# A change to a kernel

A Trainium2 kernel in raw Bass. Each change is traced through the code before it is run; then its result is given, and at the end why.

## The inputs

From the reference program:

~~~python
kernel_name = 'mk_gnn_ffn_d2_gnn_r32_17fb08'
~~~

The reference program's inputs, by name, type and shape:

~~~text
x: float32 [3125, 256]
src: int32 [50000]
dst: int32 [50000]
edge_type_64: int32 [50000]
L0_gnn_W: float32 [256, 256]
L0_gnn_a_src: float32 [8, 32]
L0_gnn_a_dst: float32 [8, 32]
L0_gnn_bias: float32 [256]
L0_ffn_Wr: float32 [256, 8]
L0_ffn_br: float32 [8]
L0_ffn_W1: float32 [8, 256, 512]
L0_ffn_b1: float32 [8, 512]
L0_ffn_W2: float32 [8, 512, 256]
L0_ffn_b2: float32 [8, 256]
L0_ffn_gamma: float32 [256]
L0_ffn_beta: float32 [256]
L1_gnn_query_emb: float32 [256]
L1_gnn_Wq: float32 [256, 256]
L1_gnn_bq: float32 [256]
L1_gnn_Wk: float32 [256, 256]
L1_gnn_bk: float32 [256]
L1_gnn_Wv: float32 [256, 256]
L1_gnn_bv: float32 [256]
L1_gnn_rel_w: float32 [64, 64]
L1_gnn_Wo: float32 [256, 256]
L1_gnn_bo: float32 [256]
L1_gnn_gamma: float32 [256]
L1_gnn_beta: float32 [256]
L1_ffn_router_w: float32 [32, 256]
L1_ffn_router_b: float32 [32]
L1_ffn_W1: float32 [32, 256, 64]
L1_ffn_b1: float32 [32, 64]
L1_ffn_W2: float32 [32, 64, 256]
L1_ffn_b2: float32 [32, 256]
~~~

## The kernel

This version passes the check below. Parts that the changes do not touch are left out, as marked.

~~~python
from contextlib import ExitStack
import numpy as np
import concourse.bass as bass
from concourse import mybir
F32 = mybir.dt.float32
BF16 = mybir.dt.bfloat16
I32 = mybir.dt.int32
U32 = mybir.dt.uint32
ALU = mybir.AluOpType
ACT = mybir.ActivationFunctionType
AX_X = mybir.AxisListType.X
P = 128
N = 3125
E = 50000
D = 256
# ... lines 16 to 23 left out
BATCH = 16
# ... lines 25 to 28 left out
BANK = 512
# ... lines 30 to 38 left out
LONG = 2 * BATCH
# ... lines 40 to 42 left out
class Chain:
    def __init__(self, eng, sem, count=0):
        self.eng, self.sem, self.count, self.at = eng, sem, count, None
    def enter(self, i, per, trips, first=0):
        self.entered, self.per, self.trips = self.count, per, trips
        self.at = None if isinstance(i, int) else self.count + (i * per if not first else i * per - first * per)
# ... lines 49 to 54 left out
    def inc(self, ins):
        ins.then_inc(self.sem, 1)
        self.count += 1
    def wait(self):
        self.eng.wait_ge(self.sem, self.value())
    def link(self, ins):
        self.inc(ins)
# ... lines 62 to 66 left out
def wait(eng, sem, value):
    if not isinstance(value, int) or value > 0:
        eng.wait_ge(sem, value)
# ... lines 70 to 78 left out
def allocate(ctx, nc, k):
    def dram(name, shape, dt):
        return nc.dram_tensor(name, shape, dt).ap()
    def sb(name, shape, dt=F32):
        return ctx.enter_context(nc.sbuf_tensor(name, shape, dt))
# ... lines 84 to 103 left out
    k.ident = sb("ident", [P, P])
# ... lines 105 to 122 left out
class Norm:
    def __init__(self, ctx, nc, k, name, turn=0, turns=1):
        self.stats = ctx.enter_context(nc.sbuf_tensor(name + "_stats", [P, UNR, 6], F32))
        self.mv = ctx.enter_context(nc.sbuf_tensor(name + "_mv", [P, UNR, 2], F32))
# ... lines 127 to 129 left out
        self.before, self.turns = k.ln_rounds + turn + 1, turns
# ... lines 131 to 134 left out
    def on_vector(self, v, c, i, x_of):
# ... lines 136 to 140 left out
        for j in range(UNR):
            ins = v.bn_aggr(self.mv[:, j, :], self.stats[:, j, :])
            if j < UNR - 1:
                c.inc(ins)
        ins.then_inc(self.var_ready, 1)
# ... lines 146 to 152 left out
def prepare_and_project(nc, k, a):
    with ExitStack() as ctx:
        def sb(name, shape, dt=F32):
            return ctx.enter_context(nc.sbuf_tensor(name, shape, dt))
        def ps(name, shape):
            return ctx.enter_context(nc.psum_tensor(name, shape, F32))
        def sem(name):
            return ctx.enter_context(nc.semaphore(name))
# ... lines 161 to 201 left out
        ps_t = [ps(f"ps0_t{i}", [P, BANK])[:, 0:D].rearrange("p (c n) -> p c n", c=DC) for i in range(2)]
# ... lines 203 to 229 left out
        def _(v):
# ... lines 231 to 315 left out
            def split_destinations(first, last):
                v.wait_ge(h_ready, last)
                at = slice(first, last)
# ... lines 319 to 339 left out
        def _(pool):
# ... lines 341 to 349 left out
            pool.memset(k.ident[:, :], 0.0).then_inc(ready, 1)
# ... lines 351 to 361 left out
            pool.affine_select(out=k.ident[:, :], in_=k.ident[:, :], compare_op=ALU.not_equal, fill=1.0,
# ... lines 363 to 400 left out
        def _(act):
            def turn(w):
                act.wait_ge(turned, w + 1)
                wait(act, mm_done, w + 1 - UNR)
                act.copy(xt[:, w % UNR, :, :], ps_t[w % 2]).then_inc(xt_ready, 1)
# ... lines 406 to 424 left out
        def _(pe):
# ... lines 426 to 431 left out
            for c in range(DC):
                for dc in range(DC):
                    mm = pe.transpose(ps_w[:, dc, c * P:(c + 1) * P], w0[:, c, dc * P:(dc + 1) * P], k.ident[:, :])
# ... lines 435 to 441 left out
            pe.transpose(ps_b[:, 32:32 + H0], k.hselT8[:, :], k.ident[0:H0, 0:H0])
            pe.transpose(ps_b[:, 48:48 + H1], k.hselT4[:, :], k.ident[0:H1, 0:H1]).then_inc(pe_done, 1)
# ... lines 444 to 450 left out
            def turn(w):
                pe.wait_ge(normed, w + 1)
                wait(pe, xt_ready, w - 1)
                for c in range(DC):
                    mm = pe.transpose(ps_t[w % 2][:, c, :], xn[:, w % XN, c * P:(c + 1) * P], k.ident[:, :])
# ... lines 456 to 462 left out
            def columns():
                pe.wait_ge(k.dve_steps, marks["rows"])
                for sc in range(SC):
                    pe.transpose(ps_a[:, sc * SP:(sc + 1) * SP], rel[:, sc, :], k.ident[0:SP, 0:SP])
                for sc in range(SC):
                    mm = pe.transpose(ps_b[:, sc * SP:(sc + 1) * SP], rows_f[:, sc, 1, :], k.ident[0:SP, 0:SP])
# ... lines 469 to 543 left out
GROUP = 4
GROUPS = BATCH // GROUP
BATCHES = STEPS // BATCH
QP = 2
PAIRS = BATCH // QP
def edges_first(nc, k, a, ctx, accs):
    H, F, PH = H0, F0, BATCH * H0
    n = "e0_"
    def sb(name, shape, dt=F32):
        return ctx.enter_context(nc.sbuf_tensor(n + name, shape, dt))
    def ps(name, shape):
        return ctx.enter_context(nc.psum_tensor(n + name, shape, F32))
    def sem(name):
        return ctx.enter_context(nc.semaphore(n + name))
    R = 3
    two = range(2)
# ... lines 560 to 566 left out
    sc2 = sb("scores2", [P, BATCH, H])
# ... lines 568 to 587 left out
    ps_t = ps("turned", [P, BANK])
    A = 2 * P
    ps_tip = ps_t[0:H, A:A + 2 * BATCH]
    ps_ctx = ps_t[0:PH, A + 2 * BATCH:A + 4 * BATCH]
    ps_fac = ps_t[:, A + 4 * BATCH:A + 4 * BATCH + H]
# ... lines 593 to 599 left out
    scored = sem("scored")
# ... lines 601 to 618 left out
    kept = [sem(f"one_hots_kept{j}") for j in two]
# ... lines 620 to 673 left out
    def _(v):
        c = k.chain_on(v)
        def scores(m):
# ... lines 677 to 679 left out
            c.link(v.tensor_reduce(sc[:, :, :], look.rearrange("p s j h -> p s h j"), AX_X, ALU.add))
            c.link(v.tensor_tensor(sc[:, :, :], sc[:, :, :], g[b][:, :, D:D + H], ALU.add))
            v.scalar_tensor_tensor(out=sc2[:, :, :], in0=sc[:, :, :], scalar=0.2, in1=sc[:, :, :],
                                   op0=ALU.mult, op1=ALU.max).then_inc(scored, 1)
        def scans(b, ini_f, ini_b):
            c.inc(v.tensor_tensor_scan(fwd[:, :], cut[b][:, 0:P], ps_t[0:PH, 0:P], ini_f, ALU.add, ALU.max))
            c.link(v.tensor_tensor_scan(bwd[:, ::-1], cut[b][:, P:0:-1], ps_t[0:PH, P - 1::-1], ini_b,
# ... lines 687 to 707 left out
        def factors(m):
            v.wait_ge(factor_ready, m + 1)
            v.scalar_tensor_tensor(out=diag[:, :], in0=k.ident[0:H, 0:H], scalar=factor[:, 0:1],
                                   in1=k.ident[0:H, 0:H], op0=ALU.mult, op1=ALU.subtract).then_inc(ctx_ready, 1)
        def differences(m, w=None, adds=()):
# ... lines 713 to 718 left out
            c.inc(v.tensor_reduce(ini[:, :], ini2[:, :, :], AX_X, ALU.add))
# ... lines 720 to 724 left out
            v.tensor_tensor(diff[:, :], ps_t[0:PH, 0:P], fwd[:, :], ALU.subtract).then_inc(diff_ready, 1)
        def rescale(m, w):
            wait(v, added, m * BATCH)
            for acc in accs:
# ... lines 729 to 732 left out
                c.inc(v.scalar_tensor_tensor(out=vals, in0=fac[:, :].unsqueeze(2).to_broadcast([P, H, F]), scalar=1.0,
                                             in1=vals, op0=ALU.add, op1=ALU.mult))
            c.wait()
        def hot(m, q):
# ... lines 737 to 739 left out
            ins = v.tensor_tensor(of_dst[q][:, :, :], k.iota_row[:, :].unsqueeze(1).to_broadcast([P, GROUP, P]),
                                  k.rel_col[:, at:at + GROUP].unsqueeze(2).to_broadcast([P, GROUP, P]), ALU.is_equal)
            if q in BY_ACT:
                ins.then_inc(hot_ready, 1)
        def values(m, q, half):
# ... lines 745 to 747 left out
            steps = slice(lo, lo + GROUP // 2)
            vals = g[m % R][:, steps, 0:D].rearrange("p s (h f) -> p s h f", h=H)
            pr = ps_p.rearrange("p (s h) -> p s h", h=H)[:, steps, :]
            ins = v.tensor_tensor(vals, vals, pr.unsqueeze(3).to_broadcast([P, GROUP // 2, H, F]), ALU.mult)
            if half:
                ins.then_inc(hot_ready, 1)
# ... lines 754 to 760 left out
        def add_bias(r):
            at = slice(r * UNR, (r + 1) * UNR)
# ... lines 763 to 811 left out
    def _(act):
        def masks(m):
# ... lines 814 to 817 left out
            act.activation(to_dst[m % R][:, :], rel[m % R][:, :], ACT.Abs, scale=-1.0, bias=k.iota_col[:, 0:1]
                           ).then_inc(distances, 1)
            act.wait_ge(distances, m + 1)
            act.activation(to_dst[m % R][:, :], to_dst[m % R][:, :], ACT.Relu, scale=-1.0, bias=k.ones[:, 0:1]
                           ).then_inc(masks_ready, 1)
        def values(m, steps):
            for s in steps:
                row = g[m % R][:, s, :]
                for h in range(H):
                    x = row[:, h * F:(h + 1) * F]
                    ins = act.activation(x, x, ACT.Copy, scale=row[:, D + h:D + h + 1])
            if steps[-1] == BATCH - 1:
                ins.then_inc(msg_ready, 1)
# ... lines 831 to 853 left out
    def _(pe):
        load_windows = windows(pe, "pe_w")
        def look_up(m, w, steps):
            if m >= BATCHES:
                return
            if steps[0] == 0:
                pe.wait_ge(masks_ready, m + 1)
                wait(pe, scored, m)
# ... lines 862 to 866 left out
        def turn_scores(m):
            pe.wait_ge(scored, m + 1)
            wait(pe, prob_in_rows, m)
            pe.transpose(ps_t[:, 0:P], sc2[:, :, :].rearrange("p s h -> p (s h)"), k.ident[:, :]
# ... lines 871 to 879 left out
        def turn_probabilities(m):
            pe.wait_ge(prob_ready, m + 1)
            pe.transpose(ps_p, prob[:, :], k.ident[:, :]).then_inc(prob_turned, 1)
# ... lines 883 to 899 left out
            turn_scores(m + 1)
            sums(m, range(0, 2))
            turn_tips(m + 1)
            sums(m, range(2, 5))
            w = load_windows(m + 2) if m + 2 < BATCHES else None
            sums(m, range(5, 6))
            for s in range(6, 14):
                sums(m, range(s, s + 1))
                if s == 7:
                    turn_context(m + 1)
                look_up(m + 2, w, range(2 * (s - 6), 2 * (s - 6) + 2))
            turn_probabilities(m + 1)
            sums(m, range(14, BATCH))
        pe.wait_ge(prob_in_rows, BATCHES)
        sums(LAST_BATCH, range(BATCH))
def edges_second(nc, k, ctx, acc):
    H, F = H1, F1
    LOTS2 = STEPS // LONG
    PAIRS2 = LONG // QP
    CHUNK = 8
    CHUNKS = STEPS // CHUNK
    CHUNK_PAIRS = CHUNK // QP
    FIRST_SUM = 12
    plo = D - H
    n = "e1_"
    def sb(name, shape, dt=F32):
        return ctx.enter_context(nc.sbuf_tensor(n + name, shape, dt))
    def ps(name, shape):
        return ctx.enter_context(nc.psum_tensor(n + name, shape, F32))
    def sem(name):
        return ctx.enter_context(nc.semaphore(n + name))
    two = range(2)
    OWN, SPARE = 40, 12
    SLOTS2 = OWN + SPARE
    own = sb("rows", [P, OWN, R1])
    spare = k.x[:, :, :].rearrange("p w d -> p (w d)")[:, 0:SPARE * R1].rearrange("p (s r) -> p s r", r=R1)
    SHIFT = (OWN - (STEPS - SLOTS2)) % SLOTS2
    ROWS_SEMS = 11
    def rows_at(t, count):
        r = (t + SHIFT) % SLOTS2
        assert r + count <= OWN or OWN <= r and r + count <= SLOTS2
        return own[:, r:r + count, :] if r < OWN else spare[:, r - OWN:r - OWN + count, :]
    def pair_at(t):
        pair = t // QP
        return pair % ROWS_SEMS, 16 * QP * (pair // ROWS_SEMS + 1)
    def pieces(m):
        cuts = [s for s in range(QP, LONG, QP) if (m * LONG + s + SHIFT) % SLOTS2 in (0, OWN)]
        return list(zip([0] + cuts, cuts + [LONG]))
    to_dst = [sb(f"to_dst{b}", [P, CHUNK * P], BF16) for b in two]
    to_typ = [sb(f"to_typ{b}", [P, CHUNK * P], BF16) for b in two]
    typ_no = sb("typ_no", [P, 1])
    cut = [sb(f"cut{b}", [P, P + 4]) for b in two]
    of_dst = [sb(f"of_dst{q}", [P, GROUP, P]) for q in range(GROUPS)]
    sc2 = sb("scores2", [P, LONG, H])
    fwd = sb("fwd", [P, P])
    bwd = sb("bwd", [P, P])
    diff = sb("diff", [P, P])
    prob = sb("prob", [P, P])
    tip = sb("tip", [P, 2, LONG])
    run = sb("run", [H, STEPS + 1])
    back = sb("back", [H, LONG + 1])
    ctxt = sb("ctxt", [H, 2, LONG])
    new_max = sb("new_max", [H, 1])
    fall = sb("fall", [H, 1])
    factor = sb("factor", [H, 1])
    diag = sb("diag", [H, H])
    node0 = [sb(f"node0_{b}", [H, P]) for b in two]
    ini2 = sb("ini2", [P, 2, LONG])
    ini = sb("ini", [P, 2])
    fac = sb("fac", [P, H])
    MW = H + D
    NB = 3
    FAC = MW + 4
    bank = [ps(f"sum{b}", [P, BANK]) for b in range(NB)]
    psm = [b[:, 0:MW] for b in bank]
    NS = 3
    taken = [sb(f"taken{j}", [P, MW]) for j in range(NS)]
    LAST_LOT = STEPS - LONG
    TAIL = LAST_LOT - 10
    by_pool = [t for t in range(TAIL) if t % BATCH in (3, 7, 13)]
    pool_no = {t: j for j, t in enumerate(by_pool)}
    message_of = {t: "act" for t in range(STEPS)}
    for t in range(TAIL, LAST_LOT):
        message_of[t] = "pool" if t % 2 else "act"
    for t in range(LAST_LOT, STEPS):
        message_of[t] = "pool" if t % 8 else "act"
    message_no = {}
    for who in ("act", "pool"):
        for j, t in enumerate(u for u in range(STEPS) if message_of[u] == who):
            message_no[t] = j + 1
    with_relation = {}
    contexts_made = {}
    ps_t = ps("turned", [P, BANK])
    A = 2 * P
    ps_tip = ps_t[0:H, A:A + 2 * LONG]
    ps_ctx = ps_t[:, A + 2 * LONG:A + 4 * LONG]
    ps_q = [ps(f"query{b}", [P, QP, D]) for b in two]
    ps_r = [ps(f"relation{b}", [P, BANK])[:, 0:QP * F].rearrange("p (s f) -> p s f", f=F) for b in two]
    labels_in = [sem(f"labels_in{b}") for b in two]
    cut_in = sem("cut_in")
    hot_in = [sem(f"hot_in{q}") for q in range(GROUPS)]
    rows_in = [sem(f"rows_in{j}") for j in range(ROWS_SEMS)]
    x_back, all_back = k.loads_in, k.expect_loads(1)
# ... lines 1003 to 1009 stand in the diff
    by_head = sem("by_head")
    by_vector = sem("by_vector")
    factor_ready = sem("factor_ready")
    diff_ready = sem("diff_ready")
    prob_ready = sem("prob_ready")
    prob_in_rows = sem("prob_in_rows")
    msg_ready = {"act": sem("msg_ready"), "pool": sem("msg_by_pool")}
    summed = sem("summed")
    copied = sem("copied")
    added = sem("added")
    def labels_of(h):
        loads = sum(1 if u % 2 else 4 if u * CHUNK % LONG == 0 else 3 for u in range(h % 2, h + 1, 2))
        return labels_in[h % 2], 16 * loads
    block = ctx.enter_context(nc.Block())
    def windows(eng, name):
        sets = []
        def load(first, count):
            regs = [eng.alloc_register(f"{n}{name}{len(sets)}_{j}") for j in range(count)]
            sets.append(regs)
            eng.load(regs, k.win_row[0:1, first:first + count])
            return [eng.snap(r, donate=True, min_val=0, max_val=WIN - 1) for r in regs]
        return load
    def message_by_tensor(eng, t):
        row = rows_at(t, 1)[:, 0, :]
        vals = row[:, D:2 * D].rearrange("p (h f) -> p h f", h=H)
        return eng.tensor_tensor(vals, vals, row[:, plo:plo + H].unsqueeze(2).to_broadcast([P, H, F]), ALU.mult)
    @block.sync
    def _(sp):
        def load_labels(h):
            b = h % 2
            sp.dma_start(to_dst[b][:, :], k.step_to[:, h * CHUNK * P:(h + 1) * CHUNK * P]).then_inc(labels_in[b], 16)
            if b:
                return
            for half in two:
                steps = slice((h + half) * CHUNK, (h + half + 1) * CHUNK)
                sp.dma_start(to_typ[h // 2 % 2][half * F:(half + 1) * F, :],
                             k.step_typ[steps, :].rearrange("s e -> (s e)").partition_broadcast(F)
                             ).then_inc(labels_in[b], 16)
            m = h * CHUNK // LONG
            if h * CHUNK % LONG == 0:
                wait(sp, summed, m * LONG - 2 * LONG)
                sp.dma_start(node0[m % 2][:, :], k.step_of[0, m * LONG, :].partition_broadcast(H)
                             ).then_inc(labels_in[b], 16)
        def load_hots(g):
            wait(sp, summed, (g - GROUPS + 1) * GROUP)
            sp.dma_start(of_dst[g % GROUPS][:, :, :], k.step_of[:, g * GROUP:(g + 1) * GROUP, :]
                         ).then_inc(hot_in[g % GROUPS], 16)
        def load_cut(m):
            b = m % 2
            sp.dma_start(cut[b][:, :], k.step_cut4[m * LONG:(m + 1) * LONG, :, :].rearrange("s h e -> (s h) e")
                         ).then_inc(cut_in, 16)
        for h in two:
            load_labels(h)
        for m in two:
# ... lines 1064 to 1066 left out
        def slot_of_labels(h):
            return (h - 1) * CHUNK_PAIRS - PAIRS2 - 2
        def slot_of_hots(g):
            return ((g - GROUPS + 1) * GROUP + FIRST_SUM - 2) // QP
# ... lines 1071 to 1086 left out
        sp.dma_start(k.x[:, :, :], k.x_rows[:, :].rearrange("(w p) d -> p w d", p=P)).then_inc(x_back, 16)
        sp.wait_ge(x_back, all_back)
    @block.gpsimd
    def _(pool):
        load_windows = windows(pool, "pool_win")
        def gather_row(t):
            at, count = pair_at(t)
            if t % QP == 0 and count > 16 * QP:
                pool.wait_ge(rows_in[at], count - 16 * QP)
            pool.indirect_dma_start(out=rows_at(t, 1)[:, 0, :], out_offset=None, in_=k.kv_rows[:, :],
                                    in_offset=bass.IndirectOffsetOnAxis(ap=k.src_col[:, t:t + 1], axis=0)
                                    ).then_inc(rows_in[at], 16)
        for t in range(SLOTS2):
            gather_row(t)
        for t in range(STEPS - SLOTS2):
            if t % 8 == 0:
                w = load_windows(t, 8)
            if t in pool_no:
                j = pool_no[t]
                pool.wait_ge(copied, j + 1)
                pool.wait_ge(added, t)
                pool.tensor_tensor(acc[:, w[t % 8], :], acc[:, w[t % 8], :], taken[j % NS][:, :], ALU.add
                                   ).then_inc(added, 1)
            pool.wait_ge(summed, t + 1)
            gather_row(t + SLOTS2)
        for t in range(STEPS - SLOTS2, STEPS):
            if t % 8 == 0 or t == STEPS - SLOTS2:
                w = load_windows(t // 8 * 8, 8)
            if t in pool_no:
                j = pool_no[t]
                pool.wait_ge(copied, j + 1)
                pool.wait_ge(added, t)
                pool.tensor_tensor(acc[:, w[t % 8], :], acc[:, w[t % 8], :], taken[j % NS][:, :], ALU.add
                                   ).then_inc(added, 1)
            if message_of[t] == "pool":
                pool.wait_ge(prob_in_rows, t // LONG + 1)
                message_by_tensor(pool, t).then_inc(msg_ready["pool"], 1)
    @block.vector
    def _(v):
        c = k.chain_on(v)
        load_windows = windows(v, "dve_win")
        def masks(h):
            v.wait_ge(*labels_of(h))
            typ = to_typ[h // 2 % 2]
            v.tensor_scalar(typ[:, :], typ[:, :], typ_no[:, 0:1], None, ALU.is_equal).then_inc(masks_ready, 1)
        def score_add(m, q):
            t = m * LONG + q * QP
            keys = rows_at(t, QP)[:, :, 0:D].rearrange("p s (h f) -> p s h f", h=H)
            at, count = pair_at(t)
            v.wait_ge(related, m * PAIRS2 + (q + 1))
# ... lines 1137 to 1153 stand in the diff
            c.inc(v.tensor_tensor_scan(bwd[:, ::-1], cut[b][:, P:0:-1], ps_t[:, P - 1::-1], ini_b, ALU.add, ALU.max))
            return c.count
        def ends_of_steps(m, made):
            v.wait_ge(k.dve_steps, made)
            v.tensor_scalar(tip[:, 0, :], k.mask4[:, :], fwd[:, P - 1:P], None, ALU.mult)
            v.tensor_scalar(tip[:, 1, :], k.mask4[:, :], bwd[:, 0:1], None, ALU.mult).then_inc(tips, 1)
        def across_steps(m):
            lo = m * LONG
            v.wait_ge(by_head, 2 * m + 1)
            c.inc(v.tensor_tensor_scan(run[:, lo + 1:lo + LONG + 1], k.joined[0:H, 1, lo:lo + LONG],
                                       ps_tip[:, 0:LONG], run[:, lo:lo + 1], ALU.add, ALU.max))
            c.inc(v.tensor_tensor_scan(back[:, LONG - 1::-1], k.joined[0:H, 2, lo:lo + LONG][:, ::-1],
                                       ps_tip[:, 2 * LONG - 1:LONG - 1:-1], NEG, ALU.add, ALU.max))
            return c.count
        def context_rows(m, made):
            lo = m * LONG
            v.wait_ge(k.dve_steps, made)
            c.inc(v.tensor_tensor(ctxt[:, 0, :], run[:, lo:lo + LONG], k.joined[0:H, 0, lo:lo + LONG], ALU.add))
            c.inc(v.tensor_tensor(ctxt[:, 1, :], back[:, 1:LONG + 1], k.joined[0:H, 0, lo + 1:lo + LONG + 1], ALU.add))
            contexts_made[m] = c.count
        def newest_maximum(m):
            v.wait_ge(k.dve_steps, contexts_made[m])
            c.inc(v.tensor_tensor(new_max[:, :], back[:, 0:1], ctxt[:, 0, 0:1], ALU.max))
            return c.count
        def fall_of_maximum(m, made):
            v.wait_ge(k.dve_steps, made)
            v.tensor_scalar(fall[:, :], ctxt[:, 0, 0:1], new_max[:, 0:1], -80.0, ALU.subtract, ALU.max
                            ).then_inc(by_vector, 1)
        def factors(m):
            v.wait_ge(factor_ready, m)
            v.scalar_tensor_tensor(out=diag[:, :], in0=k.ident[0:H, 0:H], scalar=factor[:, 0:1],
                                   in1=k.ident[0:H, 0:H], op0=ALU.mult, op1=ALU.subtract).then_inc(by_vector, 1)
        def contexts(m):
            v.wait_ge(by_head, 2 * m + 2)
            c.inc(v.tensor_tensor(ini2[:, :, :], ps_ctx.rearrange("p (j s) -> p j s", j=2),
                                  k.mask4[:, :].unsqueeze(1).to_broadcast([P, 2, LONG]), ALU.mult))
            return c.count
        def reduce_contexts(made):
            v.wait_ge(k.dve_steps, made)
            c.inc(v.tensor_reduce(ini[:, :], ini2[:, :, :], AX_X, ALU.add))
            return c.count
        def maxima(made):
            v.wait_ge(k.dve_steps, made)
            c.inc(v.tensor_tensor(fwd[:, :], fwd[:, :], bwd[:, :], ALU.max))
            return c.count
        def differences(made):
            v.wait_ge(k.dve_steps, made)
            v.tensor_tensor(diff[:, :], ps_t[:, 0:P], fwd[:, :], ALU.subtract).then_inc(diff_ready, 1)
        def rescale(m, w):
            wait(v, added, m * LONG)
            sums = acc[:, w, 0:H]
            vals = acc[:, w, H:MW].rearrange("p (h f) -> p h f", h=H)
            c.inc(v.scalar_tensor_tensor(out=sums, in0=fac[:, :], scalar=1.0, in1=sums, op0=ALU.add, op1=ALU.mult))
            c.inc(v.scalar_tensor_tensor(out=vals, in0=fac[:, :].unsqueeze(2).to_broadcast([P, H, F]), scalar=1.0,
                                         in1=vals, op0=ALU.add, op1=ALU.mult))
            c.wait()
        def add(t, w):
            if t < 0 or t in pool_no:
                return
            v.wait_ge(summed, t + 1)
            if t % LONG == LONG - 2 and t + 2 < STEPS:
                c.inc(v.tensor_copy(fac[:, :], bank[t % NB][:, FAC:FAC + H]))
            wait(v, added, t)
            v.tensor_tensor(acc[:, w[t % 8], :], acc[:, w[t % 8], :], psm[t % NB], ALU.add).then_inc(added, 1)
        c.link(v.memset(run[:, 0:1], NEG))
        c.link(v.memset(back[:, :], NEG))
        c.inc(v.memset(acc[:, :, :], 0.0))
        c.link(v.tensor_scalar(typ_no[:, :], k.iota_col[:, 0:1], float(F), -float(F), ALU.is_ge, ALU.mult))
        c.link(v.tensor_tensor(typ_no[:, :], typ_no[:, :], k.iota_col[:, 0:1], ALU.add))
        masks(0)
# ... lines 1224 to 1233 stand in the diff
            for q in range(PAIRS2):
                first = m * LONG + 2 * q - FIRST_SUM
                if more:
                    score_add(m + 1, q)
                if q == 1:
                    v.wait_ge(transposed, 2 * m + 1)
                    v.wait_ge(cut_in, 16 * max(m + 1, 2))
                    made = scans(m, NEG, NEG)
                elif q == 2:
                    made = across_steps(m)
                elif q == 3:
# ... lines 1245 to 1254 stand in the diff
                    context_rows(m, made)
                elif q == 3:
                    made = reduce_contexts(made)
# ... lines 1258 to 1265 stand in the diff
                    made = newest_maximum(m)
                elif q == 3:
                    v.wait_ge(k.dve_steps, made)
                    made = scans(m, ini[:, 0:1], ini[:, 1:2])
                if first == m * LONG and m:
                    v.wait_ge(k.dve_steps, c.count)
                    rescale(m, w[0])
                add(first, w)
                if q == 2 and m:
# ... lines 1275 to 1280 stand in the diff
        for t in range(STEPS - FIRST_SUM, STEPS):
            if t % 8 == 0:
                w = load_windows(t, 8)
            add(t, w)
    @block.scalar
    def _(act):
        def message(t):
            if message_of[t] != "act":
                return
            row = rows_at(t, 1)[:, 0, :]
            for h in range(H):
                x = row[:, D + h * F:D + (h + 1) * F]
                ins = act.activation(x, x, ACT.Copy, scale=row[:, plo + h:plo + h + 1])
            ins.then_inc(msg_ready["act"], 1)
        def fall_factor(m):
            act.wait_ge(by_vector, 2 * m - 1)
            act.activation(factor[:, :], fall[:, :], ACT.Exp).then_inc(factor_ready, 1)
        def probabilities(m):
            act.wait_ge(diff_ready, m + 1)
            act.activation(prob[:, :], diff[:, :], ACT.Exp).then_inc(prob_ready, 1)
            if m:
                take(m * LONG - NB)
            act.wait_ge(transposed, 2 * m + 2)
            turned = ps_t[:, P:2 * P].rearrange("p (s h) -> p s h", h=H)
            for lo, hi in pieces(m):
                t = m * LONG + lo
                ins = act.copy(rows_at(t, hi - lo)[:, :, plo:plo + H], turned[:, lo:hi, :])
            ins.then_inc(prob_in_rows, 1)
        def take(t):
            if t not in pool_no:
                return
            j = pool_no[t]
            act.wait_ge(summed, t + 1)
            if j >= NS:
                act.wait_ge(added, by_pool[j - NS] + 1)
            act.copy(taken[j % NS][:, :], psm[t % NB]).then_inc(copied, 1)
        for m in range(LOTS2):
            probabilities(m)
            act.wait_ge(prob_in_rows, m + 1)
            for s in range(LONG):
                t = m * LONG + s
                message(t)
                if s > NB:
                    take(t - NB)
            if m + 1 < LOTS2:
                fall_factor(m + 1)
    @block.tensor
    def _(pe):
        load_windows = windows(pe, "pe_win")
        def look(m, q):
            h, pair = m * LONG // CHUNK + q // CHUNK_PAIRS, m * PAIRS2 + q
            typ = slice(h % 2 * F, (h % 2 + 1) * F)
            if q % CHUNK_PAIRS == 0:
                pe.wait_ge(masks_ready, h // 2 + 1)
                pe.wait_ge(*labels_of(h))
            w = load_windows(m * LONG + q * QP, QP)
            if pair >= 2:
                pe.wait_ge(k.dve_steps, with_relation[pair - 2])
            for t in range(QP):
                s = q % CHUNK_PAIRS * QP + t
                for j in range(3):
# ... lines 1342 to 1348 stand in the diff
                    mm = pe.matmul(ps_q[q % 2][:, t, :], to_dst[h % 2][:, s * P:(s + 1) * P],
                                   k.by_dst[:, w[t], j, :], start=(j == 0), stop=(j == 2))
            mm.then_inc(looked, 1)
        def turn_scores(m):
            pe.wait_ge(scored, (m + 1) * PAIRS2)
            wait(pe, prob_in_rows, m)
            pe.transpose(ps_t[:, 0:P], sc2[:, :, :].rearrange("p s h -> p (s h)"), k.ident[:, :]
                         ).then_inc(transposed, 1)
        def turn_tips(m):
            pe.wait_ge(tips, m + 1)
            pe.matmul(ps_tip, k.hsel4[:, :], tip[:, :, :].rearrange("p j s -> p (j s)"), start=True, stop=True
                      ).then_inc(by_head, 1)
        def turn_context(m):
            pe.wait_ge(k.dve_steps, contexts_made[m])
            pe.matmul(ps_ctx, k.hselT4[:, :], ctxt[:, :, :].rearrange("h j s -> h (j s)"), start=True, stop=True
                      ).then_inc(by_head, 1)
        def turn_probabilities(m):
            pe.wait_ge(prob_ready, m + 1)
            pe.transpose(ps_t[:, P:2 * P], prob[:, :], k.ident[:, :]).then_inc(transposed, 1)
        def add_up(t):
            if t < 0:
                return
            m, s = t // LONG, t % LONG
            q = s // GROUP
            if s % GROUP == 0:
                g = t // GROUP
                pe.wait_ge(hot_in[g % GROUPS], 16 * (g // GROUPS + 1))
            if t >= NB and t - NB in pool_no:
                pe.wait_ge(copied, pool_no[t - NB] + 1)
            elif t >= NB:
                pe.wait_ge(added, t - NB + 1)
            if s == LONG - 2 and m + 1 < LOTS2:
                pe.wait_ge(by_vector, 2 * (m + 1))
                pe.matmul(bank[t % NB][:, FAC:FAC + H], node0[(m + 1) % 2][:, :], diag[:, :], start=True, stop=True)
            pe.wait_ge(msg_ready[message_of[t]], message_no[t])
            pe.matmul(psm[t % NB], of_dst[q % GROUPS][:, s % GROUP, :], rows_at(t, 1)[:, 0, plo:R1],
                      start=True, stop=True).then_inc(summed, 1)
        for q in range(PAIRS2):
            look(0, q)
        look(1, 0)
        for m in range(LOTS2):
            for q in range(PAIRS2):
                first = m * LONG + 2 * q - FIRST_SUM
                if q + 1 < PAIRS2:
                    if m + 1 < LOTS2:
                        look(m + 1, q + 1)
                elif m + 2 < LOTS2:
                    look(m + 2, 0)
                if q == 4:
                    turn_probabilities(m)
                add_up(first)
                add_up(first + 1)
                if q == 0:
                    turn_scores(m)
                elif q == 1:
                    turn_tips(m)
                elif q == 2:
                    turn_context(m)
        for t in range(STEPS - FIRST_SUM, STEPS):
            add_up(t)
def mix_first(nc, k, a):
    with ExitStack() as ctx:
        def sb(name, shape, dt=F32):
            return ctx.enter_context(nc.sbuf_tensor(name, shape, dt))
        def sem(name):
            return ctx.enter_context(nc.semaphore(name))
        two = range(2)
        inv = [sb(f"inv0_{b}", [P, UNR, H0]) for b in two]
        xn = [sb(f"xn1_{b}", [P, UNR, D]) for b in two]
        stats = [sb(f"ln1_stats{b}", [P, UNR, 6]) for b in two]
        std = [sb(f"ln1_std{b}", [P, UNR]) for b in two]
        shift = [sb(f"ln1_shift{b}", [P, UNR]) for b in two]
        TB = 4
        ps_t = [ctx.enter_context(nc.psum_tensor(f"ps1_t{i}", [P, BANK], F32)) for i in range(TB)]
# ... lines 1423 to 1435 left out
        def _(v):
            c = k.chain_on(v)
            def scale_of(r):
                at = slice(r * UNR, (r + 1) * UNR)
                v.wait_ge(k.ln_std, ln + r + 1)
                c.inc(v.reciprocal(k.rstd[:, at], std[r % 2][:, :]))
            def shift_of(r):
                at = slice(r * UNR, (r + 1) * UNR)
# ... lines 1444 to 1446 left out
            for r in range(WROUNDS):
                b, at = r % 2, slice(r * UNR, (r + 1) * UNR)
# ... lines 1449 to 1469 left out
                for j in range(UNR):
                    ins = v.bn_aggr(k.mv1[:, r * UNR + j, :], stats[b][:, j, :])
                    if j < UNR - 1:
                        c.inc(ins)
                ins.then_inc(k.ln_var, 1)
# ... lines 1475 to 1481 left out
        def _(act):
            def apply(r, j):
                w = r * UNR + j
                act.activation(xn[r % 2][:, j, :], k.x[:, w, :], ACT.Identity, scale=k.rstd[:, w:w + 1],
                               bias=shift[r % 2][:, j:j + 1]).then_inc(normed, 1)
            def take(r, j):
                w = r * UNR + j
                act.wait_ge(turned, w + 1)
                act.copy(k.xt[:, :, w * P:(w + 1) * P], ps_t[w % TB][:, 0:D].rearrange("p (c n) -> p c n", c=DC)
# ... lines 1491 to 1504 left out
        def _(pe):
            for w in range(WIN):
# ... lines 1507 to 1513 left out
                for dc in range(DC):
                    mm = pe.transpose(ps_t[w % TB][:, dc * P:(dc + 1) * P], of[:, dc * P:(dc + 1) * P], k.ident[:, :])
# ... lines 1516 to 1520 left out
def route_first(nc, k, a):
    with ExitStack() as ctx:
        def sb(name, shape, dt=F32):
            return ctx.enter_context(nc.sbuf_tensor(name, shape, dt))
        def sem(name):
            return ctx.enter_context(nc.semaphore(name))
# ... lines 1527 to 1532 left out
        ps = ctx.enter_context(nc.psum_tensor("ps_route", [P, BANK], F32))
# ... lines 1534 to 1541 left out
        def _(v):
            c = k.chain_on(v)
            sent = [0]
            def softmax(x, n, out):
                c.link(v.tensor_reduce(one[:, 0:1], x, AX_X, ALU.max))
# ... lines 1547 to 1549 left out
                c.link(v.tensor_reduce(one[:, 1:2], ex[:, 0:n], AX_X, ALU.add))
# ... lines 1551 to 1602 left out
def feed_first(nc, k, a):
    with ExitStack() as ctx:
        def sb(name, shape, dt=F32):
            return ctx.enter_context(nc.sbuf_tensor(name, shape, dt))
        def sem(name):
            return ctx.enter_context(nc.semaphore(name))
# ... lines 1609 to 1712 left out
        def _(v):
# ... lines 1714 to 1718 left out
            def statistics(stats, mv_of, x_of):
# ... lines 1720 to 1722 left out
                for j in range(UNR):
                    ins = v.bn_aggr(mv_of[:, j, :], stats[:, j, :])
                    if j < UNR - 1:
                        c.inc(ins)
                ins.then_inc(k.ln_var, 1)
# ... lines 1728 to 1741 left out
            for i in range(WROUNDS):
# ... lines 1743 to 1774 left out
                at = slice(i * UNR, (i + 1) * UNR)
# ... lines 1776 to 1791 left out
def feed_forward_tensors(ctx, nc, k):
    def sb(name, shape, dt=F32):
        return ctx.enter_context(nc.sbuf_tensor(name, shape, dt))
# ... lines 1795 to 1808 left out
def project_second(nc, k, a):
    with ExitStack() as ctx:
        def sb(name, shape, dt=F32):
            return ctx.enter_context(nc.sbuf_tensor(name, shape, dt))
        def sem(name):
            return ctx.enter_context(nc.semaphore(name))
        def bank(name):
            return ctx.enter_context(nc.psum_tensor(name, [P, BANK], F32))
# ... lines 1817 to 1832 left out
        ps_t = [bank(f"ps3_t{i}") for i in range(2)]
        ps_kv = [bank(f"ps3_kv{i}") for i in range(2)]
        ps_q = [bank(f"ps3_q{i}") for i in range(2)]
# ... lines 1836 to 1864 left out
        def _(pool):
            all_w = [P, UNR, D]
            pool.wait_ge(loaded, all_loaded)
            for r in range(WROUNDS):
                at, out = slice(r * UNR, (r + 1) * UNR), slice(r % 2 * UNR, (r % 2 + 1) * UNR)
# ... lines 1870 to 1899 left out
        def _(v):
            c = k.chain_on(v)
            def statistics():
# ... lines 1903 to 1905 left out
                for j in range(LATE):
                    ins = v.bn_aggr(mv[:, j, :], stats[:, j, :])
                    if j < LATE - 1:
                        c.inc(ins)
                ins.then_inc(k.ln_var, 1)
# ... lines 1911 to 1916 left out
            def take(i):
# ... lines 1918 to 1923 left out
                v.scalar_tensor_tensor(out=q[:, i % QR, :], in0=ps_q[i % 2][:, 0:D], scalar=0.125,
# ... lines 1925 to 1929 left out
            for s in range(WIN + 2):
# ... lines 1931 to 1938 left out
                elif s <= LATE:
                    v.tensor_scalar(xn[:, s - 1, :], k.x[:, EARLY + s - 1, :], mv[:, s - 1, 0:1], rstd[:, s - 1:s],
                                    ALU.subtract, ALU.mult).then_inc(normed, 1)
                elif s == LATE + 1:
                    relations()
        @block.scalar
        def _(act):
            def take(i):
                act.wait_ge(turned, i + 1)
                wait(act, mm_done, i + 1 - UNR)
                for c in range(DC):
                    ins = act.activation(xt[:, i % UNR, c, :], ps_t[i % 2][:, c * P:(c + 1) * P], ACT.Identity,
                                         bias=q01[:, c:c + 1])
                ins.then_inc(xt_ready, 1)
# ... lines 1953 to 1969 left out
        def _(pe):
            def turn(i):
# ... lines 1972 to 1974 left out
                for c in range(DC):
                    mm = pe.transpose(ps_t[i % 2][:, c * P:(c + 1) * P], normal(i)[:, c * P:(c + 1) * P], k.ident[:, :])
                mm.then_inc(turned, 1)
            def multiply(i):
# ... lines 1979 to 1983 left out
                for c in range(DC):
                    mm = pe.matmul(ps_q[i % 2][:, 0:D], xt[:, i % UNR, c, :], w[:, c, 2, :],
# ... lines 1986 to 1998 left out
def mix_second(nc, k, a):
    with ExitStack() as ctx:
        def sb(name, shape, dt=F32):
            return ctx.enter_context(nc.sbuf_tensor(name, shape, dt))
        def sem(name):
            return ctx.enter_context(nc.semaphore(name))
        def bank(name):
            return ctx.enter_context(nc.psum_tensor(name, [P, BANK], F32))
# ... lines 2007 to 2082 left out
        def _(v):
            c = k.chain_on(v)
            def message(r):
                lo, hi = GROUPS_OF[r]
                n, at, b = hi - lo, slice(lo, hi), r % 2
# ... lines 2088 to 2098 left out
            def statistics(which, r, of):
# ... lines 2100 to 2103 left out
                for w in range(lo, hi):
                    ins = v.bn_aggr(mv[:, which, w, :], stats[:, which, w - lo, :])
                    if w < hi - 1:
                        c.inc(ins)
                ins.then_inc(var_ready, 1)
# ... lines 2109 to 2112 left out
            def add_residual(r):
                v.wait_ge(xin_in[r % 2], 16 * (r // 2 + 1))
                for pair in pairs_of(r):
                    lo, hi = 2 * pair, min(2 * pair + 2, WIN)
# ... lines 2117 to 2119 left out
                    v.tensor_tensor(at, ps_y[pair % 3][:, 0:(hi - lo) * D].rearrange("p (w d) -> p w d", d=D), at,
# ... lines 2121 to 2156 left out
        def _(act):
# ... lines 2158 to 2171 left out
            for r in range(NG):
# ... lines 2173 to 2179 left out
                for w in range(lo, hi):
                    act.activation(k.comb[:, w, D:2 * D], k.comb[:, w, 0:D], ACT.Identity, scale=rstd[:, 1, w:w + 1],
# ... lines 2182 to 2197 left out
        def _(pe):
            pe.wait_ge(loaded, all_loaded)
            for dc in range(DC):
                mm = pe.transpose(ps_l[:, dc * E1:(dc + 1) * E1], rw[:, dc * P:(dc + 1) * P], k.ident[0:E1, 0:E1])
            mm.then_inc(rwt_t, 1)
            def turn(bank, src):
                for c in range(DC):
                    mm = pe.transpose(bank[:, c * P:(c + 1) * P], src[:, c * P:(c + 1) * P], k.ident[:, :])
# ... lines 2206 to 2244 left out
def place(nc, k, a):
    with ExitStack() as ctx:
        def sb(name, shape, dt=F32):
            return ctx.enter_context(nc.sbuf_tensor("place_" + name, shape, dt))
        def sem(name):
            return ctx.enter_context(nc.semaphore(name))
        before = sb("before", [P, P])
# ... lines 2252 to 2290 left out
        def _(v):
# ... lines 2292 to 2298 left out
            c.link(v.tensor_reduce(best[:, :], k.lg[:, :, :], AX_X, ALU.max))
# ... lines 2300 to 2302 left out
            c.link(v.tensor_reduce(best[:, :], cell[:, :, :], AX_X, ALU.min))
# ... lines 2304 to 2330 left out
            c.link(v.tensor_reduce(slot[:, :], cell[:, :, :], AX_X, ALU.add))
# ... lines 2332 to 2335 left out
            c.link(v.tensor_reduce(who[:, :], past[:, :, :], AX_X, ALU.add))
# ... lines 2337 to 2348 left out
def feed_second(nc, k, a, out):
    with ExitStack() as ctx:
        def sb(name, shape, dt=F32):
            return ctx.enter_context(nc.sbuf_tensor(name, shape, dt))
        def sem(name):
            return ctx.enter_context(nc.semaphore(name))
        def bank(name):
            return ctx.enter_context(nc.psum_tensor(name, [P, BANK], F32))
# ... lines 2357 to 2364 left out
        ps_t = [bank(f"ps5_t{i}") for i in range(2)]
# ... lines 2366 to 2432 left out
        def _(act):
# ... lines 2434 to 2437 left out
            for t in range(SLOTS):
                act.wait_ge(turned, t + 1)
                wait(act, up, t - HR + 1)
                act.copy(xt[t % HR][:, :, :], ps_t[t % 2][:, 0:D].rearrange("p (c n) -> p c n", c=DC)
# ... lines 2442 to 2447 left out
        def _(pe):
# ... lines 2449 to 2451 left out
            def turn(t):
                pe.wait_ge(rows_in[t % IN], 16 * (t // IN + 1))
                wait(pe, xt_ready, t - 1)
                for c in range(DC):
                    mm = pe.transpose(ps_t[t % 2][:, c * P:(c + 1) * P], rows[t % IN][:, D + c * P:D + (c + 1) * P],
                                      k.ident[:, :])
# ... lines 2458 to 2468 left out
            def turn_hidden(t):
                pe.wait_ge(hid_ready, t + 1)
                wait(pe, hid_t_ready, t - 1)
                pe.transpose(ps_h[t % 2][:, 0:P], hid[t % HR][:, :], k.ident[:, :]).then_inc(hid_turned, 1)
# ... lines 2473 to 2486 left out
def build(nc, a, out):
    k = Kernel()
    with ExitStack() as ctx:
        def sb(on, name, shape, dt=F32):
            return on.enter_context(nc.sbuf_tensor(name, shape, dt))
# ... lines 2492 to 2552 left out
~~~

## The check

Each version is built for the chip and then run in the instruction-level simulator with its race detector on. The run must end, and the outputs must be finite and agree with the reference within bounds. A version can fail by a data race, a semaphore race, a deadlock, NaN or inf, wrong values, a read of memory that it has not written, or a refusal by the build. The simulator fills memory that was never written with NaN and refuses most reads of bytes that still belong to an earlier tile.

## Change 1, to the kernel above

~~~diff
--- before.py
+++ after.py
@@ -1003,7 +1003,6 @@
     masks_ready = sem("masks_ready")
     related = sem("related")
     looked = sem("looked")
-    look_used = sem("look_used")
     scored = sem("scored")
     transposed = sem("transposed")
     tips = sem("tips")
@@ -1137,17 +1136,17 @@
             v.wait_ge(rows_in[at], count)
             c.inc(v.tensor_tensor(keys, keys, ps_r[q % 2].unsqueeze(2).to_broadcast([P, QP, H, F]), ALU.add))
             with_relation[m * PAIRS2 + q] = c.count
-        def score_multiply(m, q):
+        def score_products(m, q):
             v.wait_ge(k.dve_steps, with_relation[m * PAIRS2 + q])
             v.wait_ge(looked, m * PAIRS2 + (q + 1))
-            keys = rows_at(m * LONG + q * QP, QP)[:, :, 0:D]
-            v.tensor_tensor(keys, keys, ps_q[q % 2][:, :, :], ALU.mult).then_inc(look_used, 1)
-        def score_reduce(m, q):
-            at = slice(q * QP, (q + 1) * QP)
-            v.wait_ge(look_used, m * PAIRS2 + (q + 1))
-            keys = rows_at(m * LONG + q * QP, QP)[:, :, 0:D]
-            v.tensor_reduce(sc2[:, at, :], keys.rearrange("p s (h f) -> p s h f", h=H), AX_X, ALU.add
-                            ).then_inc(scored, 1)
+            keys = rows_at(m * LONG + q * QP, QP)
+            for t in range(QP):
+                for h in range(H):
+                    head = slice(h * F, (h + 1) * F)
+                    ins = v.tensor_tensor_reduce(
+                        out=keys[:, t, head], in0=keys[:, t, head], in1=ps_q[q % 2][:, t, head], scale=1.0, scalar=0.0,
+                        op0=ALU.mult, op1=ALU.add, accum_out=sc2[:, q * QP + t, h:h + 1])
+            ins.then_inc(scored, 1)
         def scans(m, ini_f, ini_b):
             b = m % 2
             c.inc(v.tensor_tensor_scan(fwd[:, :], cut[b][:, 0:P], ps_t[:, 0:P], ini_f, ALU.add, ALU.max))
@@ -1224,10 +1223,10 @@
         for q in range(PAIRS2):
             score_add(0, q)
             if q:
-                score_reduce(0, q - 1)
-            score_multiply(0, q)
+                score_products(0, q - 1)
             if q in (5, 13):
                 masks(q // 4 + 1)
+        score_products(0, PAIRS2 - 1)
         w = None
         for m in range(LOTS2):
             more = m + 1 < LOTS2
@@ -1245,10 +1244,6 @@
                     made = contexts(m)
                 elif q == 4 and m:
                     factors(m)
-                if q == 0:
-                    score_reduce(m, PAIRS2 - 1)
-                elif more:
-                    score_reduce(m + 1, q - 1)
                 if q == 1:
                     ends_of_steps(m, made)
                 elif q == 2:
@@ -1258,8 +1253,6 @@
                 ahead = (m + 1) * LONG // CHUNK + q // 4 + 1
                 if q % 8 == 5 and ahead < CHUNKS:
                     masks(ahead)
-                if more:
-                    score_multiply(m + 1, q)
                 if first >= 0 and first % 8 == 0:
                     w = load_windows(first, 8)
                 if q == 2 and m:
@@ -1275,6 +1268,8 @@
                     fall_of_maximum(m, made)
                 elif q == 3:
                     made = maxima(made)
+                if more:
+                    score_products(m + 1, q)
                 add(first + 1, w)
                 if q == 3:
                     differences(made)
@@ -1342,7 +1337,7 @@
                     mm = pe.matmul(ps_r[q % 2][:, t, :], to_typ[h // 2 % 2][typ, s * P:(s + 1) * P],
                                    k.by_typ[typ, j, :], start=(j == 0), stop=(j == 2))
             mm.then_inc(related, 1)
-            wait(pe, look_used, pair - 1)
+            wait(pe, scored, pair - 1)
             for t in range(QP):
                 s = q % CHUNK_PAIRS * QP + t
                 for j in range(3):
~~~

### Trace

1. Hunks in order.
 - Hunk 1 drops semaphore `look_used`.
 - Hunk 2 replaces `score_multiply` and `score_reduce` by `score_products`: 8 `tensor_tensor_reduce` per pair (QP = 2, four heads), which touch row slots, `ps_q[q % 2]` and `sc2`, then one `scored` increment.
 - Hunk 3: the opening loop calls products one pair late, with pair 15 after the loop.
 - Hunk 4 removes the reduces near the head of the main loop body.
 - Hunk 5 removes the multiply after `masks`.
 - Hunk 6 adds `score_products(m + 1, q)` before `add(first + 1, w)`.
 - Hunk 7: PE's wait before the query matmuls becomes `wait(pe, scored, pair - 1)`.

2. Hunk 1. Does a printed use of `look_used` survive? Its increment, DVE wait and PE wait are all replaced. SP lines 1071 to 1086 are left out and cannot be checked.

3. Hunk 2, operands. LONG = 32, PAIRS2 = 16. `keys[:, t, head]` is [P, 64] in SBUF, `ps_q[q % 2][:, t, head]` is [P, 64] in PSUM, and `accum_out=sc2[:, q * QP + t, h:h + 1]` is [P, 1]. The Trainium skill's PSUM page allows VectorE one tensor input from PSUM; there is one here. All is fp32. `out` equals `in0` element for element, so no shifted overlap arises. Product then sum over 64 elements with start 0.0 gives the same score as multiply and reduce, up to rounding.

4. Hunk 2, inputs. The relation-added keys are waited for by `v.wait_ge(k.dve_steps, with_relation[...])`, the query by `v.wait_ge(looked, m * PAIRS2 + (q + 1))`. Only the last of the eight increments `scored`; the vector queue is strict FIFO, and `ends_of_steps` signals two writes to `tip` the same way. The eight write disjoint row pieces and disjoint `sc2` cells, so nothing among them needs a wait.

5. Hunk 7: is a query bank rewritten too early? For pair 2, bank 0, PE waits for `scored` >= 1, so products of pair 0, the last reader of bank 0, are done. For pair 17, bank 1, it waits for 16, so pair 15 is done. Each `ps_q` is 2 x 256 x 4 = 2048 bytes, one bank, so the neighbouring pair sits in another bank.

6. Hunk 3: can the opening stop? DVE q = 0: add(0). q = 1: add(1), products(0). q = 2: add(2), products(1). `score_add(0, 2)` needs `related` 3; look(0,2) needs relation add 0 and look(0,1) finished, which needs `scored` >= 0. For q = 15, look(0,15) first needs look(0,14), which needs `scored` >= 13; DVE has issued products 0 to 13 by then. After the loop products(15) needs `looked` 16, and look(0,15) needs `scored` 14, available. look(1,0), pair 16, needs `scored` 15, also available. `masks(2)` at q = 5 comes before look(0,8) needs it.

7. Hunks 4 to 6: can the main loop stop? At DVE (m, q), `add(first)` waits for PE's `add_up(first)`, and PE runs look(m+1, q+1) just before. That look needs `scored` through pair (m+1, q-1), issued at DVE iteration q-1. At q = 0 it needs (m, 15): for m = 0 from the line after the opening loop, otherwise from iteration (m-1, 15). Products(m+1, q) need look(m+1, q), which PE issued at its iteration q-1 (or before the loop). At q = 15, look(m+2, 0) needs (m+1, 14). No cycle.

8. Now `sc2`, which has a single copy: `sc2 = sb("scores2", [P, LONG, H])`. It is read by PE's `turn_scores(m)`: `pe.wait_ge(scored, (m + 1) * PAIRS2)`, then `pe.transpose(ps_t[:, 0:P], sc2[:, :, :]..., k.ident[:, :]).then_inc(transposed, 1)`. Does the first write of the next lot wait for that read?
 Before: at q = 0 only `score_reduce(m, 15)` wrote, and the first write for lot m+1 was `score_reduce(m + 1, 0)` at q = 1, after `v.wait_ge(transposed, 2 * m + 1)` in the same iteration.
 After: at q = 0 the body already calls `score_products(m + 1, 0)`, writing `sc2[:, 0, :]` and `sc2[:, 1, :]`. The `transposed` wait is one iteration later.

9. Trip m = 0, q = 0 by hand.
 - DVE: products(0,15) brings `scored` to 16. Then `score_add(1, 0)` waits for `related` >= 17 and rows. first = -12, so `add(first)` returns at once. Products(1,0) wait for `dve_steps` at with_relation[16] and `looked` >= 17, then write `sc2` steps 0 and 1.
 - PE: look(1,0) gives `related` 17 and `looked` 17 before its main loop. In iteration q = 0 it runs look(1,1), where `wait(pe, scored, 16)` holds after products(0,15), then `add_up(-12)` and `add_up(-11)` return, then turn_scores(0) reads `sc2`.
 Thus `looked` 17 is signalled before look(1,1)'s matmuls and before the transpose; it says nothing of `sc2`. The write and the read are both released by the 16th `scored`, with no semaphore between them.

10. Could another wait close it for a middle lot, m = 5? `score_add(6, 0)` waits for `related` 97, from look(6,0) at PE iteration (4,15). `add(first)` with first = 148 waits for `summed` 149, from `add_up(148)`, which PE issues in iteration (5,0) before `turn_scores(5)`; a count reached before the transpose does not prove its end. `transposed` >= 11 is waited for only at q = 1. The earlier wait within lot 4 for its own transpose covers the old read only. The hole recurs in every lot but the last, where `more` is false.

11. Consequence. PE has look(1,1) with its six relation and six query matmuls ahead of the transpose, while DVE has little in front of its write; steps 0 and 1 of a lot can be turned with the next lot's scores. This would give wrong probabilities too, but the missing order is itself a data race on every schedule.

12. Remaining: products(m+1, q) for q >= 1 come after the `transposed` wait at q = 1. Row columns `plo` on are overwritten by probabilities only after the transposes of that lot, hence after its products. `scored` has one incrementing engine, and PE's `>=` waits tolerate the extra count.

13. Weighing: legality, PSUM banks and progress hold on the printed lines. The early write of `sc2` by products(m+1, 0) against `turn_scores(m)` on PE is unordered from the first lot, so the race detector should report it, ahead of any comparison of values. Forecast: a data race on `sc2`.

Verdict before the run: it fails with a data race (chance of passing: 4 in 100).

### Result

The version failed with a data race.

~~~text
RaceCondition: Single-core race (core 0)
WRITE(e1_scores2) without proper synchronization with prior op READ(e1_scores2) which is PE instruction #1930, but this WRITE is only synchronized with PE instructions through #1917.
Prior Instruction I-28315 :  PE Matmult wait:S[e1_scored]>=16 out=[dt.float32@e1_turned_set:[[512, 128], [1, 128]]] in=[dt.float32@ident_set:[[128, 128], [1, 128]], dt.float32@e1_scores2_set:[[128, 128], [1, 128]]] start_tensor_calc=True stop_tensor_calc=True is_transpose=True tile_size=(128, 128) tile_position=(0, 0)  update:S[e1_transposed]++1
Current Instruction I-19314 : DVE TENSOR_TENSOR_REDUCE wait:S[e1_looked]>=17 out=[dt.float32@e1_rows_set+10240:[[20480, 128], [1, 64]], dt.float32@e1_scores2_set:[[128, 128], [1, 1]]] in=[dt.float32@e1_rows_set+10240:[[20480, 128], [1, 64]], dt.float32@e1_query0_set:[[512, 128], [1, 64]], 0, 1] isa_opcode=174 verify=True op_name=TENSOR_TENSOR_REDUCE rd1_en=True subdim=0 shape=CustomDveShape.TTSS imm2=0.0 row=1 perf_max=0 stateful=False 
~~~

## Trying a fix

Steps 8 to 10 found it: the message's READ is `turn_scores(0)`, PE #1930; its WRITE is `score_products(1, 0)`, whose `looked` >= 17 orders PE only through #1917. Hunk 6's early call needs `transposed` >= 2 * m - 1 for its own lot m; a wait needs no second buffer.

~~~diff
--- before.py
+++ after.py
@@ -1140,4 +1140,6 @@
             v.wait_ge(k.dve_steps, with_relation[m * PAIRS2 + q])
             v.wait_ge(looked, m * PAIRS2 + (q + 1))
+            if q == 0 and m:
+                v.wait_ge(transposed, 2 * m - 1)
             keys = rows_at(m * LONG + q * QP, QP)
             for t in range(QP):
~~~

`transposed` reaches 2 * m - 1 when `turn_scores(m - 1)` ends, so every first write of a lot follows the old read; later pairs follow in queue order. The new risk is a deadlock, but before that transpose PE needs only the previous lot's scores and relation adds, and sums released by earlier `add` calls. Nothing there awaits the stalled products. No memory is added. Left-out SP waits and the rounding of the fused reduction remain small risks. Chance of passing: 90 in 100.

The patched version passed the check.

The run confirms that ordering the first write of a lot after `turn_scores` clears the race; the patched version was not run on a chip. The patch cures the fault and gives up overlapping that transpose with pair 0's products. Calling them right after the `transposed` wait at q = 1, before `add(first, w)`, is another place, untested. The forecast's "PE needs only" is false: `add_up` also waits for `hot_in` and `msg_ready`, and `turn_scores` for `prob_in_rows`.

## Why change 1 failed

A single-copy buffer may be rewritten when the writer has waited for a count that is given only after its last reader has finished; a count given earlier on the reader's queue is not enough. The code shows this: before the change, `score_reduce(m + 1, 0)` stood after the `transposed` wait. The Trainium skill's page "Trainium Architecture — The Big Picture" calls unsynchronised concurrent access to the same memory a real hazard, so a chip could turn lot m + 1's scores into lot m's transpose (not run).

The trace in hindsight. Step 8 decided it, finding the first write of lot m + 1 moved ahead of the `transposed` wait; step 9 named the pair that the message prints. The last sentence of step 9 is wrong about the write: the read waits for `scored` 16, but the write waits for `looked` 17, and `look(1, 0)`, which gives it, needs only `scored` 15; the write follows products(0,15) by its place in the DVE queue. That no semaphore orders the write after the read still holds. Recounted, `related` 97, `first` 148 and `transposed` 11 in step 10 hold, and so do the twelve matmuls ahead of the transpose in step 11. Step 2 left the SP lines open; the failing version got as far as the race check, so no name there stopped the build. Steps 3, 5, 6 and 7 found legality, query banks and progress sound; the patched version keeps those lines, adds the one wait, and passed. The wrong probabilities of step 11 were not seen in a run.

To carry over. When a change moves a write earlier, as this fused operation does by one iteration, check that the wait protecting the previous reader of that buffer still stands before the first new write.
